# A change to a kernel

A Trainium2 kernel in raw Bass. Each change is traced through the code before it is run; then its result is given, and at the end why.

## The inputs

From the reference program:

~~~python
kernel_name = 'mk_xattn_ffn_d1_seqx_r4_6fd75a'
~~~

The reference program's inputs, by name, type and shape:

~~~text
x: float32 [1, 2048, 256]
ctx_1024: float32 [1, 1601, 256]
mask_BxS2_bk0: bool [1, 1601]
L0_xattn_ln_x_g: float32 [256]
L0_xattn_ln_x_b: float32 [256]
L0_xattn_ln_l_g: float32 [256]
L0_xattn_ln_l_b: float32 [256]
L0_xattn_q_gamma: float32 [64]
L0_xattn_k_gamma: float32 [64]
L0_xattn_W_q: float32 [256, 256]
L0_xattn_W_kv: float32 [256, 512]
L0_xattn_W_out: float32 [256, 256]
L0_xattn_b_out: float32 [256]
L0_ffn_w1: float32 [1024, 256]
L0_ffn_conv_w: float32 [1024, 1, 3]
L0_ffn_conv_b: float32 [1024]
L0_ffn_w2: float32 [256, 1024]
~~~

## The kernel

This version passes the check below. Parts that the changes do not touch are left out, as marked.

~~~python
from contextlib import ExitStack
import numpy as np
import concourse.bass as bass
from concourse import mybir
ALU = mybir.AluOpType
ACT = mybir.ActivationFunctionType
AX = mybir.AxisListType
F32 = mybir.dt.float32
F16 = mybir.dt.float16
BF16 = mybir.dt.bfloat16
I32 = mybir.dt.int32
U8 = mybir.dt.uint8
P = 128
# ... lines 14 to 26 left out
    def __init__(self, engine, sem, before=0, passed=None):
        self.engine, self.sem, self.before, self.n, self.passed = engine, sem, before, 0, passed
# ... lines 29 to 39 left out
):
    S, D = x.shape[1], x.shape[2]
    S2 = ctx_in.shape[1]
    DH = q_gamma.shape[0]
    INNER = w_q.shape[1]
    H = INNER // DH
    HID = w1.shape[0]
    T = S // P
# ... lines 48 to 53 left out
    NT = 2 * (XP + CP)
    QUAD = 4
    HP = H // 2
    OW = DH + 1
    CHUNK = 4 * P
    NCH = S // CHUNK
    SUB = CHUNK // P
    VW = 2 * DH + 1
# ... lines 62 to 72 left out
    with es:
        def sb(name, shape, dt):
            return es.enter_context(nc.sbuf_tensor(name, shape, dt))
        def sem(name):
            return es.enter_context(nc.semaphore(name))
        sc = [es.enter_context(nc.psum_tensor(f"sc{i}", [P, 2, 512], F32)) for i in range(2)]
        heads = es.enter_context(nc.psum_tensor("heads", [P, 2, 512], F32))
        bx = es.enter_context(nc.psum_tensor("bx", [P, 512], F32))
        by = es.enter_context(nc.psum_tensor("by", [P, 512], F32))
        bank = [sc[0][:, 0, :], sc[0][:, 1, :], sc[1][:, 0, :], sc[1][:, 1, :], heads[:, 0, :], heads[:, 1, :], bx[:, :], by[:, :]]
        xs = sb("xs", [P, NT, D], F32)
        att = xs[:, T:NT, :]
# ... lines 85 to 109 left out
        grow = sb("grow", [P, 2 * DH], F32)
# ... lines 111 to 118 left out
        rec = sb("rec", [P, 2, SUB], F32)
# ... lines 120 to 137 left out
        at[0] = 3 * QUAD * CHUNK
# ... lines 139 to 142 left out
        prob = view(QUAD * 2 * CHUNK).rearrange("p (k e c) -> p k e c", k=QUAD, e=2)
        rest = view(QUAD * CHUNK).bitcast(BF16).rearrange("p (k e c) -> p k e c", k=QUAD, e=2)
# ... lines 145 to 169 left out
        uq = [qf[:, 2 * HID + n * HID // 2:2 * HID + (n + 1) * HID // 2].bitcast(F16) for n in range(2)]
        ores = [cbuf[:, (2 + n) * BT * D:(3 + n) * BT * D].rearrange("p (t d) -> p t d", t=BT) for n in range(2)]
        probh = arena[:, 0:QUAD * 2 * CHUNK].bitcast(BF16).rearrange("p (k e c two) -> p k e c two", k=QUAD, e=2, two=2)[:, :, :, :, 1]
        names = """ln_in ln_ps ln_ready w_norm w_rest w_values w_proj mask_in row_zero w_ffn pairs_in ident_ready consts zero_ready count_step
            count_ready scale_ready limit_ready max_ps max_step max_taken qst_ready kq_ready shift_col shift_ps
            shift_ready kb_ready col_in stats_step rstd_step rstd_ready z_ready zt_ready
# ... lines 176 to 182 stand in the diff
        d_x = [sem(f"x_in{i}") for i in range(XP)]
        d_c = [sem(f"c_in{i}") for i in range(CFULL + 1)]
        scores_ready = [sem(f"scores_ready{j}") for j in range(QUAD)]
        exp_done = [sem(f"exp_done{j}") for j in range(QUAD)]
        rest_ready = [sem(f"rest_ready{j}") for j in range(QUAD)]
# ... lines 188 to 202 left out
        ut = [b[:, :, :].rearrange("p b c -> p (b c)") for b in (sc[0], heads, sc[1])]
        uqt = [t[:, 0:512].bitcast(F16) for t in ut]
        ob = [bank[7][:, 0:D], bank[6][:, 0:D]]
        def edge_bank(n):
            b = bank[7][:, D:D + 2 * J] if n == 0 else bank[5][:, 0:2 * J]
            return b.rearrange("p (j e) -> p j e", e=2)
# ... lines 209 to 214 stand in the diff
            return (n * FT + t) % 2 if n < NF - 1 else (2, 0, 1, 2)[t]
        by_dve = [(NF - 2) * FT + 3, (NF - 1) * FT + 2]
        def taken(m):
            if m in by_dve:
                return s[f"uq_late{by_dve.index(m)}"], 1
# ... lines 220 to 228 left out
        def wait(engine, name, value):
            if not isinstance(value, int) or value > 0:
                engine.wait_ge(s[name] if isinstance(name, str) else name, value)
# ... lines 232 to 237 left out
        def first_projections(engine, turn, finish, last=None):
# ... lines 239 to 267 left out
        def _(sp):
# ... lines 269 to 298 left out
            def stage_keys(g, n, i, first=False):
                for pr in range(2):
# ... lines 301 to 303 left out
                    sp.dma_start(kst[:, pr, :, :, :], kk[:, g, bass.ds(i * QUAD + 2 * pr, 2), :, :]).then_inc(k_staged[pr], 16)
# ... lines 305 to 359 left out
        def _(pool):
# ... lines 361 to 375 left out
            def norm_scale(n, kind):
# ... lines 377 to 379 left out
                if kind == "latent":
                    g.tensor_scalar(rs[:, 0, :], mv[:, :, 1], 1.0 + LN_EPS, LN_EPS * LN_EPS, ALU.mult, ALU.add).then_inc(s["rstd_step"], 1)
                else:
                    g.tensor_scalar(rs[:, 0, :], mv[:, :, 1], LN_EPS, None, ALU.add).then_inc(s["rstd_step"], 1)
# ... lines 384 to 391 left out
            def bias_to_rows(n):
                row = b_out.rearrange("(a t d) -> a t d", a=1, t=1)
                pool.wait_ge(s["z_ready"], n + 1)
                pool.dma_start(xs[:, 2 * n:2 * n + 2, :], row.to_broadcast([P, 2, D]), accum_op=ALU.add).then_inc(s["bias_in"], 16)
# ... lines 396 to 404 left out
            def prep_scale(b, cols=slice(0, 2)):
                pool.wait_ge(s["prep_step"], 4 * b + 4)
# ... lines 407 to 410 left out
            def inverse_scale(m, t):
                pool.wait_ge(s["scale_step"], steps_before(m) + 1)
                g.tensor_scalar(fu[:, 1, t:t + 1], fu[:, 0, t:t + 1], QUANT_EPS, 1.0 / 127.0, ALU.max, ALU.mult).then_inc(s["scale_pool"], 1)
                pool.wait_ge(s["scale_pool"], m + 1)
                g.tensor_tensor(fu[:, 2, t:t + 1], fu[:, 1, t:t + 1], shifts[:, 3:4], ALU.pow).then_inc(s["uscale_ready"], 1)
            def scale_back(n, t):
# ... lines 417 to 422 left out
                g.tensor_tensor(fu[:, 3, t:t + 1], fu[:, 1, t:t + 1], wmean[:, 1:2], ALU.mult).then_inc(s["scale_back"], 1)
            def split_wout():
                pool.wait_ge(s["w_rest"], 48)
                pool.wait_ge(s["out_ready"], 1)
# ... lines 427 to 429 left out
                g.tensor_tensor(wout16[:, 1, :, :], wout[:, :, :], wout16[:, 0, :, :], ALU.subtract).then_inc(s["wout_ready"], 1)
# ... lines 431 to 441 left out
        def _(dve):
# ... lines 443 to 459 left out
            def key_bias():
                dve.wait_ge(s["col_in"], 16 * (CFULL + 1))
                e.tensor_scalar(kb[:, T:NT], mcol[:, :], -MASKED, MASKED + SHIFT, ALU.mult, ALU.add).then_inc(s["kb_ready"], 1)
            def gamma_product():
# ... lines 464 to 469 left out
                e.tensor_scalar(counti[64:65, 1:2], grow[64:65, DH:DH + 1], float(DH) ** 0.5, SAFE,
                                ALU.mult, ALU.is_gt).then_inc(s["limit_ready"], 1)
# ... lines 472 to 495 left out
            def squares(n, g0, par):
# ... lines 497 to 499 left out
                e.tensor_scalar(ss[:, par, 0, :].rearrange("p (t g) -> p t g", t=2)[:, :, g0:],
                                ss[:, par, 1, :].rearrange("p (t g) -> p t g", t=2)[:, :, g0:],
                                1.0 / DH, RMS_EPS * RMS_EPS, ALU.mult, ALU.max).then_inc(s["ss_ready"], 1)
            def v_low(n):
                wait(dve, "vhi_ready", n + 1)
                slots = bass.ds(2 * n, 2)
                e.tensor_tensor(v[:, slots, :, DH + 1:VW], pv, v[:, slots, :, 0:DH], ALU.subtract).then_inc(s["vlo_ready"], 1)
            def normed_heads(n, g0, par):
                wait(dve, "rms_ready", n + 1)
                wait(dve, "qkt_ready", n)
                for t in range(2):
                    r = ss[:, par, 2, t * 2 * H + g0:(t + 1) * 2 * H]
                    last = e.tensor_tensor(qkn[:, t, g0:, :], raw[par][:, t, g0:, :],
                                           r.rearrange("p (g a) -> p g a", a=1).to_broadcast([P, 2 * H - g0, DH]), ALU.mult)
                last.then_inc(s["qkn_ready"], 1)
            def k_low(n):
                wait(dve, "kh_ready", n + 1)
                slots = kk[:, :, bass.ds(2 * n, 2), :, :]
                e.tensor_tensor(slots[:, :, :, 1, :], pk.rearrange("p t g c -> p g t c"), slots[:, :, :, 0, :], ALU.subtract).then_inc(s["kl_ready"], 1)
            def q_low(n):
                wait(dve, "qh_ready", n + 1)
                cols = bass.ds(n * 2 * P, 2 * P)
                e.scalar_tensor_tensor(out=ql[:, :, cols], in0=pq.rearrange("p g t c -> p g (t c)"), scalar=gq[:, 3:4],
                                       in1=qh[:, :, cols], op0=ALU.mult, op1=ALU.subtract).then_inc(s["ql_ready"], 1)
# ... lines 524 to 560 left out
            def settle(value):
                if not isinstance(value, int):
                    dve.sem_inc(s["passed"], 1)
# ... lines 564 to 570 left out
            def remainder(n, j):
                dve.wait_ge(exp_done[j], n + 1)
                e.scalar_tensor_tensor(out=rest[:, j, :, :], in0=prob[:, j, :, :], scalar=SHRINK, in1=probh[:, j, :, :],
                                       op0=ALU.mult, op1=ALU.subtract).then_inc(rest_ready[j], 1)
# ... lines 575 to 578 left out
            def weights_mean():
                dve.wait_ge(s["wsum_ps"], 1)
                step = Chain(dve, s["wmean_step"], 0)
                step(e.tensor_reduce(wmean[:, 2:4], bx[:, 0:4].rearrange("p (w n) -> p w n", w=2), AX.X, ALU.add))
                step(e.tensor_scalar(wmean[:, 0:2], wmean[:, 2:4], 1.0 / (HID * D), QUANT_EPS, ALU.mult, ALU.max))
                e.reciprocal(wmean[:, 2:4], wmean[:, 0:2]).then_inc(s["wmean_ready"], 2)
                dve.wait_ge(s["w_rest"], 48)
                e.tensor_scalar(cw[:, :, :], cw[:, :, :], wmean[:, 0:1], None, ALU.mult)
# ... lines 587 to 609 stand in the diff
            def tile_of(b, t):
                return xs[:, bass.ds(b * 2 + t, 1), :].rearrange("p a d -> p (a d)")
            def add_attention(b):
                dve.wait_ge(s["y_ps"], b + 1)
                e.scalar_tensor_tensor(out=pair_of_tiles(b), in0=rows_bank(b)[1].rearrange("p (t d) -> p t d", t=2), scalar=1.0 / WOUT_SCALE, in1=pair_of_tiles(b),
                                       op0=ALU.mult, op1=ALU.add).then_inc(s["x1_ready"], 1)
            def heads_low(b):
                dve.wait_ge(s["ot_high"], b + 1)
                settle(b)
                e.tensor_tensor(ot16[:, 1, :], rows_bank(b)[0], ot16[:, 0, :], ALU.subtract).then_inc(s["ot_ready"], 1)
            def row_stats(b, c0=0):
                dve.wait_ge(s["x1_ready"], b + 1)
                settle(b)
                for t in range(2):
                    e.bn_stats(fst[:, c0 + t, :], tile_of(b, t)).then_inc(s["prep_step"], 1)
            def row_moments(b, c0=0):
                dve.wait_ge(s["prep_step"], 4 * b + 2)
                settle(b)
                for t in range(2):
                    e.bn_aggr(fmv[:, c0 + t, :], fst[:, c0 + t, :]).then_inc(s["prep_step"], 1)
            def row_normed(b):
                dve.wait_ge(s["rstd2_ready"], b + 1)
                settle(b)
                for t in range(2):
                    last = e.tensor_scalar(y[:, t, :], tile_of(b, t), fmv[:, t, 0:1], frs[:, 1, t:t + 1], ALU.subtract, ALU.mult)
# ... lines 635 to 638 left out
            def row_scale(b):
                dve.wait_ge(s["row_step"], 7 * b + 2)
                e.tensor_scalar(fq[:, 1, 0:2], fq[:, 0, 0:2], QUANT_EPS, 1.0 / 127.0, ALU.max, ALU.mult).then_inc(s["row_step"], 1)
            def row_inverse(b):
                dve.wait_ge(s["row_step"], 7 * b + 3)
                e.reciprocal(fq[:, 2, 0:2], fq[:, 1, 0:2]).then_inc(s["row_step"], 1)
            def row_rounded(b):
                dve.wait_ge(s["row_step"], 7 * b + 4)
                settle(b)
                for t in range(2):
                    last = e.tensor_scalar(y[:, t, :], y[:, t, :], fq[:, 2, t:t + 1], ROUND, ALU.mult, ALU.add)
                last.then_inc(s["row_step"], 1)
            def row_scaled_back(b):
                dve.wait_ge(s["row_step"], 7 * b + 5)
                settle(b)
                for t in range(2):
                    last = e.tensor_scalar(y[:, t, :], y[:, t, :], ROUND, fq[:, 1, t:t + 1], ALU.subtract, ALU.mult)
# ... lines 656 to 660 left out
            def row_low(b):
                dve.wait_ge(s["row_step"], 7 * b + 7)
                e.tensor_tensor(dq16[:, 1, :, :], y, dq16[:, 0, :, :], ALU.subtract).then_inc(s["dq_ready"], 1)
            def last_keys(nq, i):
                n = nq * 2 - 2 + i
                slots = kk[:, :, bass.ds(2 * n, 2), :, :]
                src = pk_late[i].rearrange("p t g c -> p g t c")
                dve.wait_ge(s["qkt_ready"], n + 1)
                settle(n)
                dve.wait_ge(s["kh_ready"], n + 1)
                settle(n)
                e.tensor_tensor(slots[:, :, :, 1, :], src, slots[:, :, :, 0, :], ALU.subtract).then_inc(s["kl_ready"], 1)
            def unit_with_rows(nq, b, c, hp):
                first = nq * (b + HP)
                first_quad(first, b + HP - 1, c + hp, 1 - hp)
                remainder(first + 1, 0)
                heads_low(b)
                for j in range(1, QUAD):
                    remainder(first + 1, j)
# ... lines 680 to 682 left out
                remainder(first + 2, 0)
                remainder(first + 2, 1)
                remainder(first + 2, 2)
                row_normed(b)
                remainder(first + 2, 3)
                row_largest(b)
                row_scale(b)
                remainder(first + 3, 0)
                row_inverse(b)
                remainder(first + 3, 1)
                row_rounded(b)
                remainder(first + 3, 2)
                row_scaled_back(b)
                remainder(first + 3, 3)
                row_high(b)
                remainder(first + 4, 0)
                row_low(b)
                for j in range(1, QUAD):
                    remainder(first + 4, j)
            def first_two_units(nq):
                over(3, nq, remainders)
                remainder(nq, 0)
# ... lines 705 to 710 stand in the diff
                remainders(nq + 1)
                for w in range(2):
                    remainder(nq + 2 + w, 0)
                    remainder(nq + 2 + w, 1)
                    weights_clipped(w)
# ... lines 716 to 720 left out
                dve.wait_ge(s["bias_in"], 16 * XP)
            def keys_and_first_quads(nq):
# ... lines 723 to 729 left out
                    for j in range(1, QUAD):
# ... lines 731 to 733 left out
                    for j in range(1, QUAD):
                        remainder(2, j)
            def left_tap(n, j):
                dve.wait_ge(s["center_ready"], n * J + j + 1)
                c = ct[n % 3][:, j, 1:FB]
                e.scalar_tensor_tensor(out=c, in0=hb[(n * J + j) % 3][:, 0:FB - 1], scalar=cw[:, j, 0:1], in1=c,
                                       op0=ALU.mult, op1=ALU.add).then_inc(s["left_ready"], 1)
            def right_tap(n, j):
                dve.wait_ge(s["left_ready"], n * J + j + 1)
                c = ct[n % 3][:, j, 0:FB - 1]
                e.scalar_tensor_tensor(out=c, in0=hb[(n * J + j) % 3][:, 1:FB], scalar=cw[:, j, 2:3], in1=c,
                                       op0=ALU.mult, op1=ALU.add).then_inc(s["taps_done"], 1)
            def edge_products(n):
                dve.wait_ge(s["edge_ps"], n + 1)
                e.tensor_tensor(edges[:, :, :], edge_bank(n), cw[:, :, 0:3:2], ALU.mult).then_inc(s["edge_step"], 1)
            def edge_taps(n, k):
# ... lines 750 to 753 left out
                e.tensor_tensor(c, c, edges[:, js, :], ALU.add).then_inc(s["edge_done"], 1)
            def largest(n, t):
# ... lines 756 to 761 left out
                e.tensor_scalar(fu[:, 1, t:t + 1], fu[:, 0, t:t + 1], QUANT_EPS, 1.0 / 127.0, ALU.max, ALU.mult).then_inc(s["scale_step"], 1)
                dve.wait_ge(s["scale_step"], steps_before(m) + 2)
                e.reciprocal(fu[:, 2, t:t + 1], fu[:, 1, t:t + 1]).then_inc(s["uscale_late"], 1)
            def result(n, t):
# ... lines 766 to 769 left out
                e.scalar_tensor_tensor(out=ores[m // BT % 2][:, m % BT, :], in0=product_bank(n, t), scalar=fu[:, 3, t:t + 1], in1=xs[:, m, :],
                                       op0=ALU.mult, op1=ALU.add).then_inc(s["res_ready"], 1)
            def whole(n, t):
# ... lines 773 to 775 left out
                e.tensor_scalar(uq[t % 2], uqt[turned(n, t)], -HALF_AT, None, ALU.add).then_inc(taken(m)[0], 1)
            def late_shift(i):
# ... lines 778 to 780 left out
                e.scalar_tensor_tensor(out=fq[:, 1, cols], in0=fmv[:, cols, 0], scalar=-1.0, in1=frs[:, 1, cols], op0=ALU.mult, op1=ALU.mult).then_inc(late_step[i], 1)
# ... lines 782 to 784 left out
            def late_scale(i):
                dve.wait_ge(late_step[i], 2)
                e.tensor_scalar(fq[:, 1, 2 * i:2 * i + 2], fq[:, 0, 2 * i:2 * i + 2], QUANT_EPS, 1.0 / 127.0, ALU.max, ALU.mult).then_inc(late_step[i], 1)
            def late_inverted(i):
                dve.wait_ge(late_step[i], 3)
                e.reciprocal(fq[:, 2, 2 * i:2 * i + 2], fq[:, 1, 2 * i:2 * i + 2]).then_inc(late_inverse[i], 1)
            def late_scaled_back(i):
                dve.wait_ge(late_rounded[i], 1)
                for t in range(2):
                    c = 2 * i + t
                    last = e.tensor_scalar(y_late[i][:, t, :], y_late[i][:, t, :], ROUND, fq[:, 1, c:c + 1], ALU.subtract, ALU.mult)
# ... lines 796 to 798 left out
                e.tensor_copy(dq_late[i][:, 0, :, :], y_late[i]).then_inc(late_step[i], 1)
            def late_low(i):
                dve.wait_ge(late_step[i], 5)
                e.tensor_tensor(dq_late[i][:, 1, :, :], y_late[i], dq_late[i][:, 0, :, :], ALU.subtract).then_inc(s["dq_ready"], 1)
            def feed_forward():
                left_tap(0, 0)
# ... lines 805 to 810 stand in the diff
                left_tap(0, 3)
                right_tap(0, 1)
                right_tap(0, 2)
                right_tap(0, 3)
                add_attention(NB - 2)
                edge_taps(0, 0)
# ... lines 817 to 898 left out
            with dve.Else():
# ... lines 900 to 903 left out
                with dve.Else():
# ... lines 905 to 911 left out
                    for hp in range(HP):
                        with dve.Fori(0, T) as t:
# ... lines 914 to 916 left out
                            for eh in range(2):
                                m = (t + hp * T) * 2 + eh
                                e.memset(largest_score[:, 0:1], -3e38).then_inc(s["max_step"], 1)
                                with dve.Fori(0, nq) as i:
# ... lines 921 to 926 left out
                                    e.tensor_copy(mqs[64:65, :], mrow[64:65, bass.ds(i * (QUAD * P), QUAD * P)]).then_inc(s["kq_ready"], 1)
# ... lines 928 to 933 left out
                                e.tensor_scalar(y[:, 0, 0:1], largest_score[:, 0:1], -1.0, MASKED,
                                                ALU.mult, ALU.max).then_inc(s["shift_col"], 1)
# ... lines 936 to 941 left out
                with dve.Fori(0, NCH - 1) as c:
                    for hp in range(HP):
                        b = c * HP + hp
                        first = nq * (b + HP)
# ... lines 946 to 973 left out
        def _(act):
            a_ = nc.scalar
# ... lines 976 to 981 left out
            with nc.allow_non_contiguous_dma(reason="a few hundred numbers, one per partition"):
                for i in range(2):
                    act.dma_start(gq[i * DH:(i + 1) * DH, 0:1], q_gamma.rearrange("(d a) -> d a", a=1)).then_inc(s["w_norm"], 16)
                    act.dma_start(gq[i * DH:(i + 1) * DH, 1:2], k_gamma.rearrange("(d a) -> d a", a=1)).then_inc(s["w_norm"], 16)
            act.dma_start(grow[64:65, 0:DH], q_gamma.rearrange("(a d) -> a d", a=1)).then_inc(s["w_norm"], 16)
            act.dma_start(grow[64:65, DH:2 * DH], k_gamma.rearrange("(a d) -> a d", a=1)).then_inc(s["w_norm"], 16)
            act.wait_ge(s["ln_ps"], 1)
            a_.activation(lng[:, :, :, :].rearrange("p i c k -> p (i c k)"), bank[2][:, 0:4 * KD], ACT.Copy).then_inc(s["ln_ready"], 1)
# ... lines 990 to 1003 left out
            def square(n, g0, par):
                wait(act, "raw_ready", n + 1)
                wait(act, "ss_ready", 2 * n)
                a_.activation(sq[:, :, g0:, :], raw[par][:, :, g0:, :], ACT.Square).then_inc(s["sq_ready"], 1)
            def k_high(n):
                wait(act, "qkt_ready", n + 1)
                a_.activation(kk[:, :, bass.ds(2 * n, 2), 0, :], pk.rearrange("p t g c -> p g t c"), ACT.Copy).then_inc(s["kh_ready"], 1)
            def v_high(n):
                wait(act, "v_ps", n + 1)
                a_.activation(v[:, bass.ds(2 * n, 2), :, 0:DH], pv, ACT.Copy).then_inc(s["vhi_ready"], 1)
            def q_high(n):
                cols = bass.ds(n * 2 * P, 2 * P)
                a_.activation(qh[:, :, cols], pq.rearrange("p g t c -> p g (t c)"),
                              ACT.Copy, scale=gq[:, 3:4]).then_inc(s["qh_ready"], 1)
# ... lines 1018 to 1047 left out
            def settle(value):
                if not isinstance(value, int):
                    act.sem_inc(s["passed"], 1)
# ... lines 1051 to 1057 left out
            def last_high(nq, i):
                n = nq * 2 - 2 + i
                act.wait_ge(s["qkt_ready"], n + 1)
                settle(nq)
                a_.activation(kk[:, :, bass.ds(2 * n, 2), 0, :], pk_late[i].rearrange("p t g c -> p g t c"), ACT.Copy).then_inc(s["kh_ready"], 1)
            def weights_summed(n):
# ... lines 1064 to 1066 left out
                a_.activation(sizes, half, ACT.Abs, accum_out=wsum[:, n:n + 1]).then_inc(s["wabs_ready"], 1)
            def weights_rounded(w, half):
                src = (w1raw, w2raw)[w][:, half * (HID * D // P // 2):(half + 1) * (HID * D // P // 2)]
                act.wait_ge(s["wmean_ready"], 2)
                a_.activation(src, src, ACT.Identity, scale=wmean[:, 2 + w:3 + w], bias=shifts[:, 0:1]).then_inc(s["wround_ready"], 1)
            def weights_t(w, half):
                act.wait_ge(s["wt_ps"], w + 1)
                dst = w1t[:, half, :] if w == 0 else w2t[:, half * 4:(half + 1) * 4, :].rearrange("p j d -> p (j d)")
                a_.activation(dst, (bx if half == 0 else by)[:, :].bitcast(F16), ACT.Identity, bias=shifts[:, 1:2]).then_inc(s["wt_ready"], 1)
            def exponential(n, i, j):
                act.wait_ge(scores_ready[j], n + 1)
                settle(n)
                a_.activation(prob[:, j, :, :], sc[(j + 1) % 2][:, :, :], ACT.Exp, bias=kb[:, bass.ds(i * QUAD + j, 1)]).then_inc(exp_done[j], 1)
# ... lines 1080 to 1085 stand in the diff
            def rows_t(b):
                act.wait_ge(s["xd_ps"], b + 1)
                for t in range(2):
                    last = a_.activation(xd[:, :, :, bass.ds(b * 2 * P + t * P + 1, P)],
                                         rows_bank(b)[0].bitcast(F16).rearrange("p (t k e c) -> p t k e c", t=2, k=KD, e=2)[:, t, :, :, :], ACT.Copy)
                last.then_inc(s["xd_ready"], 1)
            def first_two_units(nq):
                if isinstance(nq, int):
                    over(2, nq - 3, lambda i: exponentials(i, i))
                else:
                    with act.If(nq > XP // 2 + 1):
                        over(2, nq - 3, lambda i: exponentials(i, i))
                exponentials(nq - 3, nq - 3)
                weights_summed(0)
                exponential(nq - 2, nq - 2, 0)
                exponential(nq - 2, nq - 2, 1)
                weights_summed(1)
                exponential(nq - 2, nq - 2, 2)
                exponential(nq - 2, nq - 2, 3)
                weights_summed(2)
                exponential(nq - 1, nq - 1, 0)
                exponential(nq - 1, nq - 1, 1)
# ... lines 1108 to 1114 stand in the diff
                weights_rounded(0, 1)
                exponential(nq + 1, 1, 2)
                weights_rounded(1, 0)
                exponential(nq + 1, 1, 3)
                weights_rounded(1, 1)
                over(2, nq - 2, lambda i: exponentials(nq + i, i))
                for w in range(2):
                    exponential(nq * 2 - 2 + w, nq - 2 + w, 0)
                    exponential(nq * 2 - 2 + w, nq - 2 + w, 1)
                    weights_t(w, 0)
                    exponential(nq * 2 - 2 + w, nq - 2 + w, 2)
                    exponential(nq * 2 - 2 + w, nq - 2 + w, 3)
# ... lines 1127 to 1133 stand in the diff
                rows_t(b)
            def center(n, j):
                act.wait_ge(s["h_ps"], n * J + j + 1)
                if n > 2:
                    act.wait_ge(s["ut_ps"], (n - 2) * FT)
                a_.activation(ct[n % 3][:, j, :], hb[(n * J + j) % 3], ACT.Identity, scale=cw[:, j, 1:2],
# ... lines 1140 to 1143 left out
            def silu(n, k):
                act.wait_ge(s["edge_done"], n * FT + k + 1)
                c = ct[n % 3][:, 2 * k:2 * k + 2, :]
                a_.activation(c, c, ACT.Silu).then_inc(s["u_ready"], 1)
            def quantize(n, t):
# ... lines 1149 to 1154 left out
                a_.activation(uf[t % 2], ut[turned(n, t)], ACT.Identity, scale=fu[:, 2, t:t + 1], bias=shifts[:, 0:1]).then_inc(s["uf_ready"], 1)
            def whole(n, t):
# ... lines 1157 to 1159 left out
                a_.activation(uq[t % 2], uqt[turned(n, t)], ACT.Identity, bias=shifts[:, 1:2]).then_inc(s["uq_ready"], 1)
            def late_heads_t(i):
                b = NB - 2 + i
                act.wait_ge(s["ot_ps"], b + 1)
                a_.activation(ot_late[i].rearrange("p t k c -> p (t k c)"), rows_bank(b)[0], ACT.Copy).then_inc(s["ot_ready"], 1)
            def late_norm(i):
                b = NB - 2 + i
                act.wait_ge(late_step[i], 1)
                for t in range(2):
                    c = 2 * i + t
                    last = a_.activation(y_late[i][:, t, :], xs[:, b * 2 + t, :], ACT.Identity, scale=frs[:, 1, c:c + 1], bias=fq[:, 1, c:c + 1])
                last.then_inc(late_normed[i], 1)
            def late_rounding(i):
                act.wait_ge(late_inverse[i], 1)
                for t in range(2):
                    last = a_.activation(y_late[i][:, t, :], y_late[i][:, t, :], ACT.Identity, scale=fq[:, 2, 2 * i + t:2 * i + t + 1], bias=shifts[:, 2:3])
                last.then_inc(late_rounded[i], 1)
# ... lines 1177 to 1182 stand in the diff
                late_heads_t(1)
                a_.activation(largest_score[:, 0:1], halves[:, 0:1], ACT.Silu)
                center(0, 4)
                silu(0, 0)
                silu(0, 1)
                center(0, 5)
# ... lines 1189 to 1234 left out
            with act.If(quads + look < XP // 2 + 2):
                fixed = XP // 2 + 1
                act.wait_ge(s["kb_ready"], 1)
                exponential(0, 0, 0)
                exponential(0, 0, 1)
                last_high(fixed, 0)
                exponential(0, 0, 2)
                exponential(0, 0, 3)
                exponentials(1, 1)
                last_high(fixed, 1)
                first_two_units(fixed)
                for b in range(HP * (NCH - 1)):
                    unit(fixed, b)
                feed_forward()
            with act.Else():
# ... lines 1250 to 1253 left out
                with act.If(look < 1):
                    exponentials(0, 0)
# ... lines 1256 to 1267 left out
        def _(pe):
            t_ = nc.tensor
# ... lines 1270 to 1276 left out
            t_.transpose(bank[2][:, 0:4 * KD], lnrow, ident[0:4 * KD, 0:4 * KD]).then_inc(s["ln_ps"], 1)
# ... lines 1278 to 1331 left out
            def weights_total():
                pe.wait_ge(s["wabs_ready"], 4)
                t_.matmul(bx[:, 0:4], ones[:, :], wsum[:, :], start=True, stop=True).then_inc(s["wsum_ps"], 1)
            def transpose_weights(w):
# ... lines 1336 to 1338 left out
                for j in range(J):
                    for k in range(KD):
# ... lines 1341 to 1344 left out
                        dst = (bx if half == 0 else by)[:, :].bitcast(F16)[:, col * P:(col + 1) * P]
# ... lines 1346 to 1348 left out
            def transpose_heads(b):
                pe.wait_ge(s["heads_done"], (b // HP + 1) * HP)
# ... lines 1351 to 1354 left out
                last.then_inc(s["ot_ps"], 1)
            def out_project(b):
                pe.wait_ge(s["ot_ready"], b + 1)
                wait(pe, "x1_ready", b)
# ... lines 1359 to 1365 left out
                last.then_inc(s["y_ps"], 1)
            def transpose_rows(b):
                pe.wait_ge(s["dq_ready"], b + 1)
# ... lines 1369 to 1374 left out
            def path(nq):
                fixed = isinstance(nq, int)
                def settle():
                    if not fixed:
                        pe.sem_inc(s["passed"], 1)
# ... lines 1380 to 1389 left out
                settle()
                def last_keys(i):
                    n = nq * 2 - 2 + i
                    pe.wait_ge(s["qkn_ready"], n + 1)
                    settle()
                    for t in range(2):
                        for g in range(HP):
                            last = t_.transpose(pk_late[i][:, t, g, :], qkn[:, t, H + 2 * g:H + 2 * g + 2, :].rearrange("p e d -> p (e d)"), ident[:, :])
                    last.then_inc(s["qkt_ready"], 1)
                def all_operands():
                    pe.wait_ge(s["kl_ready"], nq * 2)
                    settle()
                    pe.wait_ge(s["vlo_ready"], nq * 2)
                    settle()
                def largest_scores():
                    pe.wait_ge(s["lnt_ready"], nq * 2)
                    settle()
                    pe.wait_ge(s["kl_ready"], nq * 2 - 2)
                    settle()
                    pe.wait_ge(s["ql_ready"], XP)
                    pe.wait_ge(s["raw_ready"], nq * 2)
                    settle()
# ... lines 1412 to 1414 left out
                    for hp in range(HP):
                        with pe.Fori(0, T) as t:
                            pe.wait_ge(s["qst_ready"], t + hp * T + 1)
                            settle()
                            for eh in range(2):
                                m = (t + hp * T) * 2 + eh
                                rows = slice(eh * DH, (eh + 1) * DH)
                                with pe.Fori(0, nq) as i:
                                    pe.wait_ge(s["kq_ready"], nq * m + i + 1)
                                    settle()
                                    for n, (q_, k_) in enumerate(((0, 0), (1, 0), (0, 1))):
                                        t_.matmul(bank[0], qst[rows, q_, :], kqs[rows, k_, :], start=(n == 0), stop=False)
                                    t_.matmul(bank[0], ones[64:65, :], mqs[64:65, :], start=False, stop=True).then_inc(s["max_ps"], 1)
                                pe.wait_ge(s["shift_col"], m + 1)
                                t_.transpose(bank[1][:, 0:P], y[:, 0, 0:P], ident[:, :]).then_inc(s["shift_ps"], 1)
                    pe.wait_ge(s["shift_ready"], T * H)
                def score(c, hp, n, j, shifted, begins=False):
                    if begins:
                        pe.wait_ge(q_staged[hp], c * 32 + 32)
                        settle()
                    if j % 2 == 0:
                        pe.wait_ge(k_staged[j // 2], n * 16 + 16)
                        settle()
                    wait(pe, exp_done[(j + 2) % QUAD], n + j // 2)
                    settle()
                    for r, (k_, q_) in enumerate(((0, 0), (0, 1), (1, 0))):
                        for eh in range(2):
                            rows = slice(eh * DH, (eh + 1) * DH)
                            last = t_.matmul(sc[(j + 1) % 2][:, eh, :], kst[rows, j // 2, j % 2, k_, :], qs[rows, hp, q_, :],
                                             start=(r == 0), stop=(r == 2 and not shifted))
                    if shifted:
                        for eh in range(2):
                            last = t_.matmul(sc[(j + 1) % 2][:, eh, :], one16[0:1, :], shrow[0:1, hp * 2 + eh, bass.ds(c * CHUNK, CHUNK)],
                                             start=False, stop=True)
                    last.then_inc(scores_ready[j], 1)
                def values(hp, n, i, j, first, last_tile):
                    pe.wait_ge(rest_ready[j], n + 1)
                    for eh in range(2):
                        row = vt[:, bass.ds(i * (QUAD * H) + j * H + hp * 2 + eh, 1), :].rearrange("p a n -> p (a n)")
# ... lines 1454 to 1469 stand in the diff
                        pe.wait_ge(s["kl_ready"], nq * 2 - 2)
                        settle()
                    values(hp, n, i, 0, first, False)
                    values(hp, n, i, 1, False, False)
                    if between is not None:
# ... lines 1475 to 1481 left out
                def rows_and_first_products(n):
                    transpose_rows(NB - 3)
                    for j in (0, 2):
                        pe.wait_ge(exp_done[j], n + 1)
                        settle()
                    hidden(0, 0)
                    hidden(0, 1)
                def attention(shifted):
                    score(0, 0, 0, 0, shifted, True)
                    pe.wait_ge(s["raw_ready"], nq * 2)
                    settle()
# ... lines 1493 to 1495 left out
                    settle()
                    pe.wait_ge(s["ql_ready"], XP)
                    score(0, 0, 0, 1, shifted)
                    for hp in range(HP):
# ... lines 1500 to 1508 left out
                        quad(0, hp, hp, base + nq - 1, nq - 1, False, (0, 1) if hp == 0 else (1, 0), shifted).then_inc(s["out_ready"], 1)
                        if hp == 0:
                            weights_total()
                    pe.wait_ge(s["wout_ready"], 1)
                    def unit(cc, hp, nxt):
# ... lines 1514 to 1521 left out
                        quad(c, hp, b + HP, base + nq - 1, nq - 1, False, nxt, shifted, (rows_and_first_products, None) if nxt == () else (transpose_rows, b)).then_inc(s["out_ready"], 1)
                    for cc in range(NCH - 1):
                        unit(cc, 0, (cc + 1, 1))
                        unit(cc, 1, (cc + 2, 0) if cc < NCH - 2 else ())
                return largest_scores, attention
            def hidden(n, j):
# ... lines 1528 to 1531 left out
                for k in range(KD):
                    for w in range(2):
                        last = t_.matmul(hb[m % 3], w1t[:, k, j * P:(j + 1) * P], xd[:, k, w, n * FB + 1:n * FB + 1 + FB],
# ... lines 1535 to 1540 left out
            def hidden_edges(n):
                pe.wait_ge(s["xd_ready"], min(NB, 2 * n + 3) if n else NB - 2)
                if n == 1:
                    pe.wait_ge(s["x1_ready"], NB)
# ... lines 1545 to 1554 left out
            def tokens_first(n, t):
                m = n * FT + t
                if m < 2:
                    pe.wait_ge(s["x1_ready"], NB - 1 + m)
# ... lines 1559 to 1582 left out
            def late_heads_first(i):
                b = NB - 2 + i
                pe.wait_ge(s["heads_done"], NCH * HP)
# ... lines 1586 to 1588 left out
                last.then_inc(s["ot_ps"], 1)
            def late_project(i):
                b = NB - 2 + i
                pe.wait_ge(s["ot_ready"], b + 1)
# ... lines 1593 to 1595 left out
                last.then_inc(s["y_ps"], 1)
            def late_rows_first(i):
                b = NB - 2 + i
                pe.wait_ge(s["dq_ready"], b + 1)
# ... lines 1600 to 1605 left out
            def feed_forward():
# ... lines 1607 to 1618 left out
                pe.wait_ge(s["x1_ready"], NB - 1)
# ... lines 1620 to 1702 left out
~~~

## The check

Each version is built for the chip and then run in the instruction-level simulator with its race detector on. The run must end, and the outputs must be finite and agree with the reference within bounds. A version can fail by a data race, a semaphore race, a deadlock, NaN or inf, wrong values, a read of memory that it has not written, or a refusal by the build. The simulator fills memory that was never written with NaN and refuses most reads of bytes that still belong to an earlier tile.

## Change 1, to the kernel above

~~~diff
--- before.py
+++ after.py
@@ -176,7 +176,7 @@
             lnt_ready v_ps proj_ready raw_ready vhi_ready vlo_ready sq_ready ss_ready rms_ready qkn_ready
             qkt_ready kh_ready kl_ready qh_ready ql_ready wabs_ready wsum_ps wmean_step
             wmean_ready wround_ready wq_ready wt_ps wt_ready out_ready rec_step
-            heads_done ot_ps ot_high ot_ready y_ps wout_step wout_ready bias_in x1_ready prep_step rstd2_step
+            heads_done heads_free low_sums ot_ps ot_high ot_ready y_ps wout_step wout_ready bias_in x1_ready prep_step rstd2_step
             rstd2_ready dq_ready xd_ps xd_ready h_ps edge_ps center_ready left_ready taps_done edge_step edge_done
             u_ready row_step ut_ps scale_step scale_pool scale_back uscale_ready uscale_late uf_ready uqt_ps uq_ready uq_late0 uq_late1 o_ps res_ready pad_done passed""".split()
         s = {n: sem(n) for n in names}
@@ -209,6 +209,8 @@
         def product_bank(n, t):
             return ob[t % 2 if n == NF - 1 else 0]
         row_banks = [(bx[:, :], by[:, :]), (bank[0], bank[1]), (bank[4], bank[5])]
+        wide = heads[:, :, 0:(SUB - 1) * VW].rearrange("p e (s n) -> p e s n", n=VW)
+        both = y.rearrange("p t d -> p (t d)")[:, 0:2 * (SUB - 1) * DH].rearrange("p (e s d) -> p e s d", e=2, d=DH)
         def rows_bank(b):
             return row_banks[max(0, b - NB + 3) if isinstance(b, int) else 0]
         def turned(n, t):
@@ -587,23 +589,35 @@
             def remainders(n):
                 for j in range(QUAD):
                     remainder(n, j)
-            wide = heads[:, :, 0:SUB * OW].rearrange("p e (s n) -> p e s n", n=OW)
             def sums_inverted(v):
                 dve.wait_ge(s["out_ready"], v + 1)
-                e.reciprocal(rec[:, :, :], wide[:, :, :, DH]).then_inc(s["rec_step"], 1)
+                e.reciprocal(rec[:, :, :], heads[:, :, DH:(SUB - 1) * VW + DH + 1:VW]).then_inc(s["rec_step"], 1)
             def heads_weighed(v, c, hp):
                 dst = att[:, bass.ds(c * SUB, SUB), hp * 2 * DH:(hp + 1) * 2 * DH].rearrange("p s (e d) -> p e s d", e=2)
                 dve.wait_ge(s["rec_step"], v + 1)
                 settle(v)
+                e.tensor_tensor(dst[:, :, SUB - 1, :], heads[:, :, (SUB - 1) * VW:(SUB - 1) * VW + DH],
+                                rec[:, :, SUB - 1:SUB].to_broadcast([P, 2, DH]), ALU.mult)
+                dve.wait_ge(s["low_sums"], v + 1)
+                settle(v)
                 for eh in range(2):
-                    last = e.tensor_tensor(dst[:, eh, :, :], wide[:, eh, :, 0:DH],
-                                           rec[:, eh, :].rearrange("p (s a) -> p s a", a=1).to_broadcast([P, SUB, DH]), ALU.mult)
+                    last = e.tensor_tensor(both[:, eh, :, :], wide[:, eh, :, 0:DH], both[:, eh, :, :], ALU.add)
+                last.then_inc(s["heads_free"], 1)
+            def sums_weighed(v, c, hp):
+                dst = att[:, bass.ds(c * SUB, SUB), hp * 2 * DH:(hp + 1) * 2 * DH].rearrange("p s (e d) -> p e s d", e=2)
+                dve.wait_ge(s["heads_free"], v + 1)
+                settle(v)
+                for eh in range(2):
+                    last = e.tensor_tensor(dst[:, eh, 0:SUB - 1, :], both[:, eh, :, :],
+                                           rec[:, eh, 0:SUB - 1].rearrange("p (s a) -> p s a", a=1).to_broadcast([P, SUB - 1, DH]), ALU.mult)
                 last.then_inc(s["heads_done"], 1)
             def first_quad(n, v, c, hp):
                 remainder(n, 0)
                 sums_inverted(v)
                 heads_weighed(v, c, hp)
-                for j in range(1, QUAD):
+                remainder(n, 1)
+                sums_weighed(v, c, hp)
+                for j in range(2, QUAD):
                     remainder(n, j)
             def pair_of_tiles(b):
                 return xs[:, bass.ds(b * 2, 2), :]
@@ -705,6 +719,7 @@
                 sums_inverted(0)
                 heads_weighed(0, 0, 0)
                 remainder(nq, 1)
+                sums_weighed(0, 0, 0)
                 weights_mean()
                 remainder(nq, 2)
                 remainder(nq, 3)
@@ -805,6 +820,7 @@
                 right_tap(0, 0)
                 sums_inverted(NCH * HP - 1)
                 heads_weighed(NCH * HP - 1, NCH - 1, HP - 1)
+                sums_weighed(NCH * HP - 1, NCH - 1, HP - 1)
                 edge_products(0)
                 left_tap(0, 1)
                 left_tap(0, 2)
@@ -1080,6 +1096,12 @@
             def exponentials(n, i):
                 for j in range(QUAD):
                     exponential(n, i, j)
+            def low_sums(v):
+                act.wait_ge(s["out_ready"], v + 1)
+                settle(v)
+                wait(act, "heads_done", v)
+                wait(act, "dq_ready", v - 1)
+                a_.activation(both, wide[:, :, :, OW:VW], ACT.Copy).then_inc(s["low_sums"], 1)
             def heads_high(b):
                 act.wait_ge(s["ot_ps"], b + 1)
                 a_.activation(ot16[:, 0, :], rows_bank(b)[0], ACT.Copy).then_inc(s["ot_high"], 1)
@@ -1108,7 +1130,11 @@
                 weights_summed(3)
                 exponential(nq - 1, nq - 1, 2)
                 exponential(nq - 1, nq - 1, 3)
-                exponentials(nq, 0)
+                exponential(nq, 0, 0)
+                exponential(nq, 0, 1)
+                low_sums(0)
+                exponential(nq, 0, 2)
+                exponential(nq, 0, 3)
                 weights_rounded(0, 0)
                 exponential(nq + 1, 1, 0)
                 exponential(nq + 1, 1, 1)
@@ -1127,7 +1153,11 @@
                     weights_t(w, 1)
             def unit(nq, b):
                 first = nq * (b + HP)
-                exponentials(first, 0)
+                exponential(first, 0, 0)
+                exponential(first, 0, 1)
+                low_sums(b + HP - 1)
+                exponential(first, 0, 2)
+                exponential(first, 0, 3)
                 heads_high(b)
                 exponentials(first + 1, 1)
                 over(2, nq, lambda i: exponentials(first + i, i))
@@ -1177,6 +1207,7 @@
             def feed_forward():
                 center(0, 0)
                 center(0, 1)
+                low_sums(NCH * HP - 1)
                 center(0, 2)
                 center(0, 3)
                 late_heads_t(0)
@@ -1454,16 +1485,19 @@
                         for sub in range(SUB):
                             hi = probh[:, j, eh, sub * P:(sub + 1) * P]
                             lo = rest[:, j, eh, sub * P:(sub + 1) * P]
-                            o = heads[:, eh, sub * OW:(sub + 1) * OW]
-                            t_.matmul(o, hi, row[:, 0:OW], start=first and sub == 0, stop=False, skip_group_check=True)
-                            t_.matmul(o[:, 0:DH], hi, row[:, OW:VW], start=False, stop=False, skip_group_check=True)
+                            o = heads[:, eh, sub * VW:sub * VW + OW]
+                            if sub < SUB - 1:
+                                t_.matmul(heads[:, eh, sub * VW:(sub + 1) * VW], hi, row[:, 0:VW], start=first and sub == 0, stop=False, skip_group_check=True)
+                            else:
+                                t_.matmul(o, hi, row[:, 0:OW], start=False, stop=False, skip_group_check=True)
+                                t_.matmul(o[:, 0:DH], hi, row[:, OW:VW], start=False, stop=False, skip_group_check=True)
                             mm = t_.matmul(o, lo, row[:, 0:OW], start=False, stop=last_tile, skip_group_check=True)
                     return mm
                 def quad(c, hp, unit, n, i, first, nxt, shifted, between=None):
                     score(c, hp, n, 2, shifted)
                     score(c, hp, n, 3, shifted)
                     if first:
-                        wait(pe, "heads_done", unit)
+                        wait(pe, "heads_free", unit)
                     if first and isinstance(unit, int) and unit == 0:
                         pe.wait_ge(s["vlo_ready"], nq * 2)
                         settle()
~~~

### Trace

1. Hunks, in order.
   - Names: adds semaphores `heads_free` and `low_sums`.
   - Shared views: `wide` becomes the first three subtiles of `heads` at pitch VW, and `both` views part of `y`.
   - DVE helpers: `sums_inverted` uses a strided slice. `heads_weighed` is split and `sums_weighed` added. `first_quad` is reordered.
   - DVE `first_two_units` and `feed_forward`: each gains a `sums_weighed` call.
   - ACT: new `low_sums(v)`, called in `first_two_units`, `unit` and `feed_forward`.
   - PE `values`: pitch VW and one wide matmul for subtiles 0 to 2. `quad` waits on `heads_free`.

2. Sizes. `gq[i * DH:(i + 1) * DH]` for two heads and the paired-head transposes fit DH = 64, so OW = 65 and VW = 129. SUB = 4. `rows_bank(b)[1]` viewed as `(t d)` with t = 2 over 512 columns gives D = 256. Subtiles start at columns 0, 129, 258 and 387. The first three end at 387, and the last writes 387 to 452. Does anything cross the 512-column bank? A full-width last subtile would end at 516, but the `else` branch narrows it, so every matmul stays inside one bank.

3. Written bits. Only the `first and sub == 0` matmul has start; it clears its whole bank and writes columns 0 to 128. Subtiles 1 and 2 find clear bits, overwrite 129 columns, and their `lo` matmul adds to the first 65. Subtile 3 writes 387:452 with clear bits, then adds hi-by-low and lo-by-high. Later tiles accumulate everywhere. Columns 65 to 128 of each wide subtile hold hi-by-low alone, to be added later, so the arithmetic is the same sum. Do these columns lack `stop=True`? Yes. The Trainium skill's PSUM page says last_mm has no observable effect and allows a synchronised read of a partial sum; the matmuls also carry `skip_group_check=True`.

4. Operands. `heads[:, :, DH:(SUB - 1) * VW + DH + 1:VW]` is 64:452:129, giving 64, 193, 322, 451: four sums, matching `rec` [P, 2, 4]. `heads[:, :, 387:451]` is [P, 2, 64], as are `dst[:, :, 3, :]` and the broadcast of `rec[:, :, 3:4]`. `both` takes 2·3·64 = 384 of y's 512 elements per partition. The activation has [P, 2, 3, 64] on both sides, an arity already used by `square`. Each DVE add has one PSUM input and one SBUF input. All legal.

5. DVE chain for v. `heads_weighed` waits `rec_step`, scales subtile 3, waits `low_sums`, then `both = wide + both`, with `heads_free` on the second add. `sums_weighed` waits `heads_free >= v + 1` before reading `both`, so the same-engine read after write has its semaphore. `heads_done` rises on the last product. Each new semaphore has a single incrementing engine and only grows, so no wait can be met by a different increment.

6. PE reuse of `heads`. `wait(pe, "heads_free", unit)` at unit v+1 needs count v+1. By then DVE has read the sums, subtile 3 and the high columns; ACT's low-column read finished before `low_sums`, which DVE awaited. So PE cannot overwrite an unread column.

7. Reuse of `y` through `both`. In `unit(nq, b)`, v = b + HP - 1 = b + 1 with HP = 2. ACT waits `heads_done >= b + 1`, so `sums_weighed(b)` has finished with `both`. It also waits `dq_ready >= b`, so `row_low(b - 1)` has finished with `y`. For b = 0 these are 1 and 0 (skipped); for b = 3 they are 4 and 3. At the end, v = NB - 1 waits `dq_ready >= NB - 2`, the `row_low(NB - 3)` of the last unit. `row_normed(b)` then writes y after `sums_weighed(b + 1)` in DVE order, behind the `rstd2_ready` chain.

8. First use, `low_sums(0)`: only `out_ready >= 1`. The shift columns kept in `y[:, 0, ...]` are consumed by PE transposes before attention, hence before `out_ready`. `y`'s allocation is left out, so an alias with another buffer cannot be examined; no printed line shows one.

9. Deadlock? ACT does exponentials 0 and 1 of the next quad, then waits `out_ready`, which the previous unit's last values raise. Those need previous-unit exponentials and remainders, among other work, but not this `low_sums`. PE's scores 2 and 3 need `exp_done[0]` and `exp_done[1]`, already raised; then PE waits `heads_free`. DVE needs `exp_done[0]`, `out_ready` and `low_sums`, all available, and remainder 1 still follows `heads_weighed`. At the tail ACT does centers 0 and 1, whose `hidden(0, 0)` and `hidden(0, 1)` sit inside the last quad, then `low_sums`. DVE's first taps need only center 0. PE's late heads wait all `heads_done`, which `sums_weighed(NCH * HP - 1, ...)` completes. No cycle.

10. Can ACT and DVE read one PSUM bank together? `sums_inverted` and the subtile-3 product read banks 4 and 5 after `out_ready >= v + 1`; `low_sums` reads the same banks after the same count. Nothing orders them: DVE waits `low_sums` only after the subtile-3 product. The Trainium skill's PSUM page says a ScalarE read with a VectorE read of one bank and quadrant collides on the chip. The check, however, is the simulator with its race detector. These are two reads of unchanged bytes, in disjoint columns too. Whether the detector reports reads against reads is not shown. This is the one open exposure.

11. Dynamic paths. `settle` follows the first wait in `low_sums`, and `heads_done` and `dq_ready` follow without it. `normed_heads` also places two register waits before an operation, and each wait still blocks ACT in order. Calls on ACT and DVE pair one for one: v = 0, then each b + HP - 1, then NCH·HP - 1.

12. Weighing. Values, counts, shapes and bank limits close. The riskiest new access is ACT's write of `both` over `y`, closed by `wait(act, "dq_ready", v - 1)` with `wait(act, "heads_done", v)`. The unordered read pair on banks 4 and 5 is a real hazard on silicon and the leading way to fail, as a bank conflict, if the detector counts reads. Since no write is unordered, a pass is the likelier forecast.

Verdict before the run: it passes the check (chance of passing: 64 in 100).

### Result

The version failed with a data race.

~~~text
PsumBankConflict: PSUM bank conflict (core 0): Activation READ(heads) and the earlier DVE READ(heads) both use PSUM bank 4, partitions 0-31, and nothing orders them: the earlier instruction is DVE instruction #169 and engine Activation is only synchronized with DVE instructions through #167.
Prior Instruction I-1253 : DVE Reciprocal wait:S[out_ready]>=1 out=[dt.float32@rec_set:[[8, 128], [1, 8]]] in=[dt.float32@heads_set+64:[[1024, 128], [512, 2], [129, 4]]]  update:S[rec_step]++1
Current Instruction I-3986 : ACT Activation wait:S[out_ready]>=1 out=[dt.float32@arena_set+10244:[[11268, 128], [1, 384]]] in=[dt.float32@heads_set+65:[[1024, 128], [512, 2], [129, 3], [1, 64]], 0, 1, 0] func=ActivationFunctionType.Copy  update:S[low_sums]++1
~~~

## Trying a fix

Step 10 already found this read pair. `sums_inverted` is DVE #169; `low_sums` on Activation waits only `out_ready` >= 1, so it is synchronized through #167, and both read bank 4. The subtile-3 product in `heads_weighed` is equally unordered; both DVE reads need ordering against it.

~~~diff
--- before.py
+++ after.py
@@ -597,8 +597,8 @@
                 dve.wait_ge(s["rec_step"], v + 1)
                 settle(v)
+                dve.wait_ge(s["low_sums"], v + 1)
+                settle(v)
                 e.tensor_tensor(dst[:, :, SUB - 1, :], heads[:, :, (SUB - 1) * VW:(SUB - 1) * VW + DH],
                                 rec[:, :, SUB - 1:SUB].to_broadcast([P, 2, DH]), ALU.mult)
-                dve.wait_ge(s["low_sums"], v + 1)
-                settle(v)
                 for eh in range(2):
                     last = e.tensor_tensor(both[:, eh, :, :], wide[:, eh, :, 0:DH], both[:, eh, :, :], ALU.add)
@@ -1098,5 +1098,5 @@
                     exponential(n, i, j)
             def low_sums(v):
-                act.wait_ge(s["out_ready"], v + 1)
+                act.wait_ge(s["rec_step"], v + 1)
                 settle(v)
                 wait(act, "heads_done", v)
~~~

`rec_step` >= v + 1 puts the ACT read after the reciprocal, which itself follows `out_ready`; `low_sums` then precedes the subtile-3 product and both adds. ACT has already issued exponentials 0 and 1, or centers 0 and 1 at the tail, so DVE can reach the reciprocal without a cycle. Each count still rises once per v on one engine. The remaining risk is a hidden alias of `y` in the arena; a pass is likelier. Chance of passing: 80 in 100.

The patched version passed the check.

The pass confirms that the reported pair is now ordered; the patched version was not run on a chip. The patch cures the fault: `low_sums` waits for the reciprocal, and the subtile-3 product waits for ACT's copy. It gives up that product's overlap with the copy, which the shared banks forbid anyway. No run tested the moved product alone.

## Why change 1 failed

PSUM accesses by two engines must be ordered by bank and quadrant, reads against reads and disjoint columns included. The message applies this rule, and the Trainium skill's PSUM page states it: where the accesses overlap on a chip, it measures ScalarE-read with VectorE-read as raising `PSUM_COLLISION`, with mostly wrong data read. Before the change, the printed code had DVE alone making these reads of `heads`; ACT had no `low_sums`.

The trace in hindsight. Step 10 found the pair and wrote "Nothing orders them", then left it open with "Whether the detector reports reads against reads is not shown." Step 12 went wrong by turning that into "Since no write is unordered, a pass is the likelier forecast." A detector that knows only byte conflicts was assumed. The result shows that the check counts a PSUM bank conflict among its data races, and the page that step 10 cites includes reads against reads and disjoint columns, so a failure was the better forecast.

Step 9 is right that the waits form no cycle. Step 5 describes DVE's later wait on `low_sums` correctly; in the failing version that wait orders the adds, not the reciprocal or the last-subtile product before it.

The trace's remaining doubt, an alias of `y`, rests on left-out lines. The patched version passes with `both` at the same place and its `heads_done` and `dq_ready` waits unchanged.

To carry over. When a change gives an engine an access to a PSUM bank that another engine also accesses, check that a wait, or a chain of waits, orders the two wherever they share a bank and a quadrant, with reads against reads and disjoint columns included.
